# A change to a kernel

A Trainium2 kernel in raw Bass. Each change is traced through the code before it is run; then its result is given, and at the end why.

## The inputs

From the reference program:

~~~python
kernel_name = 'mk_seq_preln_d4_jaxref_r8_6b16f7'
~~~

The reference program's inputs, by name, type and shape:

~~~text
L0_attn_x: float32 [8, 512, 128]
L0_attn_Wq: float32 [128, 128]
L0_attn_Wk: float32 [128, 64]
L0_attn_Wv: float32 [128, 64]
L0_attn_memory: float32 [64, 64]
L0_attn_memory_norm: float32 [64]
L0_attn_memory_weight: float32 [1]
L0_ffn_gate_v: float32 [8, 128]
L0_ffn_gate_g: float32 [8]
L0_ffn_gate_b: float32 [8]
L0_ffn_w1_v: float32 [8, 512, 128]
L0_ffn_w1_g: float32 [8, 512]
L0_ffn_b1: float32 [8, 512]
L0_ffn_w2_v: float32 [8, 128, 512]
L0_ffn_w2_g: float32 [8, 128]
L0_ffn_b2: float32 [8, 128]
L1_attn_qK: float32 [128, 128]
L1_attn_qV: float32 [128, 128]
L1_attn_kK: float32 [128, 128]
L1_attn_kV: float32 [128, 128]
L1_attn_vK: float32 [128, 128]
L1_attn_vV: float32 [128, 128]
L1_attn_pK: float32 [128, 128]
L1_attn_pV: float32 [128, 128]
L1_attn_fK: float32 [512, 128]
L1_attn_fV: float32 [512, 128]
L1_ffn_Wg: float32 [128, 6]
L1_ffn_bg: float32 [6]
L1_ffn_W1: float32 [6, 128, 256]
L1_ffn_b1: float32 [6, 256]
L1_ffn_W2: float32 [6, 256, 128]
L1_ffn_b2: float32 [6, 128]
L2_attn_fw_in_w: float32 [512, 128]
L2_attn_fw_conv_w: float32 [256, 1, 4]
L2_attn_fw_conv_b: float32 [256]
L2_attn_fw_xproj_w: float32 [40, 256]
L2_attn_fw_dt_w: float32 [256, 8]
L2_attn_fw_dt_b: float32 [256]
L2_attn_fw_Alog: float32 [256, 16]
L2_attn_fw_Dp: float32 [256]
L2_attn_fw_out_w: float32 [128, 256]
L2_attn_bw_in_w: float32 [512, 128]
L2_attn_bw_conv_w: float32 [256, 1, 4]
L2_attn_bw_conv_b: float32 [256]
L2_attn_bw_xproj_w: float32 [40, 256]
L2_attn_bw_dt_w: float32 [256, 8]
L2_attn_bw_dt_b: float32 [256]
L2_attn_bw_Alog: float32 [256, 16]
L2_attn_bw_Dp: float32 [256]
L2_attn_bw_out_w: float32 [128, 256]
L2_attn_proj_w: float32 [128, 256]
L2_attn_proj_b: float32 [128]
L2_attn_ln_w: float32 [128]
L2_attn_ln_b: float32 [128]
L2_ffn_gate_W: float32 [128, 8]
L2_ffn_W1: float32 [8, 128, 64]
L2_ffn_b1: float32 [8, 64]
L2_ffn_W2: float32 [8, 64, 128]
L2_ffn_b2: float32 [8, 128]
L2_ffn_Ws1: float32 [128, 64]
L2_ffn_bs1: float32 [64]
L2_ffn_Ws2: float32 [64, 128]
L2_ffn_bs2: float32 [128]
L2_ffn_route_scale: float32 []
L3_attn_Wq: float32 [128, 128]
L3_attn_Wk: float32 [128, 128]
L3_attn_Wv: float32 [128, 128]
L3_ffn_gate_w: float32 [16, 128]
L3_ffn_expert_bias: float32 [16]
L3_ffn_w_gate: float32 [16, 128, 128]
L3_ffn_w_up: float32 [16, 128, 128]
L3_ffn_w_down: float32 [16, 128, 128]
L3_ffn_shared_gate_w: float32 [128, 128]
L3_ffn_shared_up_w: float32 [128, 128]
L3_ffn_shared_down_w: float32 [128, 128]
~~~

## The kernel

This version passes the check below. Parts that the changes do not touch are left out, as marked.

~~~python
from contextlib import ExitStack
import concourse.bass as bass
from concourse import mybir
F32 = mybir.dt.float32
BF16 = mybir.dt.bfloat16
ALU = mybir.AluOpType
ACT = mybir.ActivationFunctionType
AX = mybir.AxisListType
P = 128
NB = 8
L = 512
T = NB * L
NT = T // P
TC = L // P
D = 128
# ... lines 16 to 23 left out
    def __init__(self, eng, sem, base=0):
        self.eng, self.sem, self.value = eng, sem, base
# ... lines 26 to 31 left out
def stage_setup(nc, S, inp, fs):
    pending, clears = S.pending, S.clears
    S.pending, S.clears, S.n_cleared = [], [], len(clears)
    with nc.Block() as block:
# ... lines 36 to 54 left out
        def _(pool):
            for buf in clears:
                nc.gpsimd.memset(buf[:, :], 0.0).then_inc(S.cleared, 1)
            nc.gpsimd.memset(S.ident[:, :], 0.0).then_inc(S.setup_step, 1)
# ... lines 59 to 73 left out
def layer_norm(nc, S, src, dst, finish=None):
# ... lines 75 to 77 left out
    S.pending, S.clears, S.primes = [], [], []
# ... lines 79 to 81 left out
    with ExitStack() as ctx:
# ... lines 83 to 105 left out
        def _(pe):
# ... lines 107 to 128 left out
            nc.tensor.transpose(turned[:, :], parts[:, :], S.ident[:, :]).then_inc(S.ln_turned, 1)
# ... lines 130 to 185 left out
def gates(nc, S, f, h):
    E, EG, K, kind = f.E, f.EG, f.K, f.kind
    with ExitStack() as ctx:
# ... lines 189 to 212 left out
        def _(pe):
            pe.wait_ge(f.loaded, 16 * f.n_loads)
# ... lines 215 to 229 left out
        def _(act):
# ... lines 231 to 233 left out
            if kind == "softmax":
                act.wait_ge(f.shifted_done, 1)
                nc.scalar.activation(score[:, :, :], score[:, :, :], ACT.Exp).then_inc(f.score_done, 1)
            for c in range(NB):
                act.wait_ge(f.turned_done, c + 1)
                nc.scalar.activation(f.gates_b[:, c * L:(c + 1) * L],
                                     turned[:, c % 2, :, :].rearrange("p t n -> p (t n)"),
                                     ACT.Copy).then_inc(f.turned_copied, 1)
# ... lines 242 to 297 left out
def experts(nc, S, f, h):
    U, R, LAG = len(f.units), 4, 2
    gated = f.units[0].up is not None
# ... lines 301 to 308 left out
    with ExitStack() as ctx:
# ... lines 310 to 362 left out
        def _(dve):
# ... lines 364 to 374 left out
            with dve.Fori(0, NB) as c:
# ... lines 376 to 390 left out
                nc.vector.tensor_tensor(S.x[:, chunk(c)], S.x[:, chunk(c)], y[:, :], ALU.add).then_inc(f.added, 1)
def normalise_weights(nc, S, f):
    E, HT = f.E, 4
    with ExitStack() as ctx:
# ... lines 395 to 404 left out
        def _(act):
            act.wait_ge(f.loaded, 16 * f.n_loads)
# ... lines 407 to 431 left out
        def _(dve):
# ... lines 433 to 442 left out
            nc.vector.tensor_tensor(w2, w2, norm2[:, :].rearrange("p (e o d) -> p e o d", e=E, o=1)
                                    .to_broadcast([P, E, HT, D]), ALU.mult).then_inc(f.prep_done, 1)
# ... lines 445 to 463 left out
    s, sem = State(), S.sem
# ... lines 465 to 487 left out
    S.at = s
    S.setup_primes += [(s.maxed, 3), (s.exp_done, 2), (s.pv_done, 2), (s.evacuated, 2)]
def attend(nc, S, a):
# ... lines 491 to 493 left out
    with ExitStack() as ctx:
# ... lines 495 to 515 left out
        if a.causal:
            SPAN = [[(0, 0, L), (L, P, L - P)], [(0, 2 * P, 2 * P), (2 * P, 3 * P, P)]]
        else:
            SPAN = [[(0, 0, L), (L, 0, L)]] * 2
# ... lines 520 to 541 left out
        def _(sp):
# ... lines 543 to 566 left out
            def body(b, A, B, k):
                first = isinstance(b, int) and b == 0
# ... lines 569 to 655 left out
        def _(pe):
# ... lines 657 to 678 left out
            def scores_of_keys(bb, w, j, k):
# ... lines 680 to 685 left out
                for kt in range(2):
                    col, first, wide = SPAN[kp][kt]
# ... lines 688 to 694 left out
            def products(bb, w, k, kt):
# ... lines 696 to 702 left out
                col, first, wide = SPAN[kp][kt]
# ... lines 704 to 742 left out
        def _(act):
# ... lines 744 to 750 left out
            def evacuate(bb, g):
# ... lines 752 to 754 left out
                nc.scalar.activation(pv_sb[g % 2][:, :], pv[:, :], ACT.Copy).then_inc(s.evacuated, 1)
# ... lines 756 to 805 left out
    s, sem = State(), S.sem
# ... lines 807 to 813 left out
    S.pj = s
    S.setup_primes += [(s.copied, 3), (s.q_parts, 2), (s.k_parts, 2), (s.stored[0], STORES), (s.stored[1], STORES)]
def layer0_project(nc, S, inp, a):
    s, sem = S.pj, S.sem
# ... lines 818 to 820 left out
    loaded, prepared, ready = sem("m0_loaded"), sem("m0_prepared"), sem("m0_ready")
    KV = a.KVH * DH
    with ExitStack() as ctx:
# ... lines 824 to 840 left out
        def _(sp):
            sp.dma_start(wq[:, :], inp["L0_attn_Wq"]).then_inc(loaded, 16)
            sp.dma_start(wkv[:, 0:KV], inp["L0_attn_Wk"]).then_inc(loaded, 16)
            sp.dma_start(wkv[:, KV:], inp["L0_attn_Wv"]).then_inc(loaded, 16)
            sp.dma_start(S.w_mem[:, :], across(inp["L0_attn_memory_weight"], 1)).then_inc(loaded, 16)
            sp.wait_ge(ready, 1)
            for g in range(2):
                sp.dma_start(mem[KV * g:KV * g + KV, KV * g:KV * g + KV], inp["L0_attn_memory"]).then_inc(loaded, 16)
                sp.dma_start(norm[KV * g:KV * g + KV, :],
                             inp["L0_attn_memory_norm"].rearrange("(p o) -> p o", o=1)).then_inc(loaded, 16)
# ... lines 851 to 866 left out
        def _(pe):
            pe.wait_ge(loaded, 16 * 8)
            pe.wait_ge(prepared, 2)
# ... lines 870 to 896 left out
        def _(act):
            act.wait_ge(loaded, 16 * 8)
            nc.scalar.activation(S.w_mem[:, :], S.w_mem[:, :], ACT.Sigmoid).then_inc(prepared, 1)
            with act.Fori(0, NB // 2) as i:
                for k in range(2):
# ... lines 902 to 904 left out
                    nc.scalar.activation(qf[k][:, :], q_ps[:, :], ACT.Copy).then_inc(s.copied, 1)
                    act.wait_ge(s.projected, 3 * c + 2)
                    act.wait_ge(s.k_parts, c + 1)
                    nc.scalar.activation(kf[k][:, :], k_ps[0:KV, :], ACT.Copy).then_inc(s.copied, 1)
                    act.wait_ge(s.projected, 3 * c + 3)
                    act.wait_ge(s.stored[k], STORES // 2 * (c - k) + STORES)
                    nc.scalar.activation(vf[k][:, :, :], v_ps[:, :, 0:KV], ACT.Copy).then_inc(s.copied, 1)
# ... lines 912 to 928 left out
        def _(dve):
# ... lines 930 to 935 left out
            dve.wait_ge(prepared, 1)
            dve.wait_ge(ready, 4)
            nc.vector.tensor_scalar(S.w_dot[:, :], S.w_mem[:, :], -1.0, 1.0, ALU.mult, ALU.add)
            nc.vector.tensor_scalar(norm_w[:, :], norm_w[:, :], norm[:, 0:1], None, ALU.mult).then_inc(prepared, 1)
# ... lines 940 to 947 left out
            def elu(c, base):
                chain = Chain(dve, s.q_step, base)
                dve.wait_ge(expd, c + 1)
                chain(nc.vector.tensor_scalar(sg[:, :], e[:, :], -1.0, 1.0, ALU.mult, ALU.add))
                chain(nc.vector.reciprocal(sg[:, :], sg[:, :]))
                chain(nc.vector.tensor_tensor(sg[:, :], e[:, :], sg[:, :], ALU.mult))
                nc.vector.scalar_tensor_tensor(out=sg[:, :], in0=sg[:, :], scalar=2.0, in1=high[:, :],
                                               op0=ALU.mult, op1=ALU.add).then_inc(sigma, 1)
            def merge(c, base):
# ... lines 957 to 960 left out
                nc.vector.scalar_tensor_tensor(out=S.x[:, chunk(c)], in0=inv[:, :], scalar=S.w_mem[:, 0:1],
                                               in1=S.x[:, chunk(c)], op0=ALU.mult, op1=ALU.add).then_inc(merged, 1)
# ... lines 963 to 973 left out
def combine(nc, S, a, dst, weight=None):
    sem, nm = S.sem, a.name
# ... lines 976 to 978 left out
    with ExitStack() as ctx:
# ... lines 980 to 1008 left out
        def _(dve):
            dve.wait_ge(den_loaded, 16)
            nc.vector.reciprocal(den[:, :], den[:, :]).then_inc(inverse, 1)
            for b in range(NB):
# ... lines 1013 to 1017 left out
                else:
# ... lines 1019 to 1021 left out
                    nc.vector.scalar_tensor_tensor(out=to, in0=num[:, b % 4, :], scalar=weight, in1=to,
                                                   op0=ALU.mult, op1=ALU.add).then_inc(multiplied, 1)
# ... lines 1024 to 1029 left out
    s, sem = State(), S.sem
# ... lines 1031 to 1041 left out
    S.pt = s
    S.setup_primes += [(s.expd, 2), (s.turned, 4), (s.taken, 2), (s.summed, 2), (s.merged, 1)]
def pattention(nc, S, name, src, keys, values, groups, a=None, merge=None):
# ... lines 1045 to 1049 left out
    first = [sum(groups[:g]) for g in range(ng)]
# ... lines 1051 to 1055 left out
    with ExitStack() as ctx:
# ... lines 1057 to 1117 left out
        def _(pe):
            if s.loaded_count:
                pe.wait_ge(s.loaded, s.loaded_count)
            with pe.Fori(0, NB // 2) as i:
                for u in range(10):
# ... lines 1123 to 1129 left out
                    if u >= 2:
# ... lines 1131 to 1133 left out
                        for n in range(nt):
                            last = nc.tensor.transpose(tp[:, v % 2, n * P:(n + 1) * P], prob[:, v % 4, n, :],
                                                       S.ident[:, :])
# ... lines 1137 to 1160 left out
        def _(act):
            with act.Fori(0, NB // 2) as i:
                for u in range(10):
                    if u < 8:
                        act.wait_ge(s.negated, tile(i, u) + 1)
                        act.wait_ge(s.turned, tile(i, u) + 1)
                        for g in range(ng):
                            last = nc.scalar.activation(
                                prob[:, u % 4, first[g]:first[g] + groups[g], :],
                                sc[:, u % 2, first[g] * P:(first[g] + groups[g]) * P].rearrange("p (n m) -> p n m", m=P),
                                ACT.Exp, bias=neg[:, u % 4, g:g + 1], scale=scale,
                                accum_out=total[:, u % 4, g:g + 1])
                        last.then_inc(s.expd, 1)
                    if u >= 2:
# ... lines 1175 to 1179 left out
                        nc.scalar.activation(turned[k][:, :, (v % 4) * P:(v % 4 + 1) * P],
                                             tp[:, v % 2, 0:nt * P].rearrange("p (n m) -> p n m", m=P),
                                             ACT.Copy).then_inc(s.taken, 1)
                        if v % 4 == 3 and a is not None:
# ... lines 1184 to 1186 left out
                            nc.scalar.activation(qf[k][:, :], outs[0][:, :], ACT.Copy).then_inc(pj.copied, 1)
                            act.wait_ge(pj.projected, 3 * (pc + c) + 2)
                            act.wait_ge(pj.k_parts, pc + c + 1)
                            nc.scalar.activation(kf[k][:, :], outs[1][:, :], ACT.Copy).then_inc(pj.copied, 1)
                            act.wait_ge(pj.projected, 3 * (pc + c) + 3)
                            act.wait_ge(pj.stored[k], s0 + STORES * i + STORES)
                            nc.scalar.activation(vf[k][:, :], outs[2][:, :], ACT.Copy).then_inc(pj.copied, 1)
        @block.vector
        def _(dve):
# ... lines 1196 to 1202 left out
            def norm(i, u):
# ... lines 1204 to 1206 left out
                for g in range(ng):
                    p = prob[:, u % 4, first[g]:first[g] + groups[g], :]
# ... lines 1209 to 1228 left out
def layer1_attention(nc, S, inp):
    a = new_attention(nc, S, "a1", 16, True)
    s = S.pt
    with ExitStack() as ctx:
# ... lines 1233 to 1237 left out
        s.loaded = S.sem("a1_loaded")
        loads = [(keys[:, 0:P], inp["a1_qKT"]), (keys[:, P:2 * P], inp["a1_kKT"]), (keys[:, 2 * P:], inp["a1_vKT"]),
# ... lines 1240 to 1242 left out
        S.pending += [(dst, src, s.loaded) for dst, src in loads]
        s.loaded_count = 16 * len(loads)
# ... lines 1245 to 1248 left out
        def merge_inner(dve, c, y):
            nc.vector.tensor_tensor(g[:, chunk(c)], S.h[:, chunk(c)], y[:, :], ALU.add).then_inc(s.merged, 1)
# ... lines 1251 to 1253 left out
        def merge_outer(dve, c, y):
            nc.vector.tensor_tensor(g[:, chunk(c)], g[:, chunk(c)], y[:, :], ALU.add).then_inc(s.merged, 1)
            dve.wait_ge(s.merged, s.merged_base + c + 2)
            nc.vector.tensor_tensor(S.x[:, chunk(c)], S.x[:, chunk(c)], g[:, chunk(c)], ALU.add)
# ... lines 1258 to 1260 left out
         (-1.43055840539456, 2.7158022586526567), (-2.329466773006516, 0.4346164918572432))
LOG1P_SCALE = 0.0051261021233726485
def layer2_mamba(nc, S, inp):
    sem = S.sem
    INNER, STATES, RANK, TAPS = 2 * D, 16, D // 16, 4
    H2 = INNER // P
# ... lines 1267 to 1278 stand in the diff
            cols = {}
            width = 0
            for name, n in (("in", 2 * INNER), ("xproj", H2 * (96 + RANK)), ("out", H2 * D), ("dt_b", H2),
                            ("conv_b", H2), ("Dp", H2), ("Alog", H2 * STATES)):
                cols[name] = (width, width + n)
                width += n
            pack = [si(f"pack{d}", [P, width]) for d in range(2)]
            def w(d, name):
                lo, hi = cols[name]
                return pack[d][:, lo:hi]
            taps = [si(f"taps{d}", [P, TAPS, INNER]) for d in range(2)]
            dt_w = [si(f"dt_w{d}", [96 + RANK, INNER]) for d in range(2)]
            diag = [si(f"diag{d}", [P, H2, P]) for d in range(2)]
            neg_a = [si(f"neg_a{d}", [P, H2 * STATES]) for d in range(2)]
            capped_a = [si(f"capped_a{d}", [P, H2, STATES]) for d in range(2)]
# ... lines 1294 to 1299 left out
            decay = si("decay", [P, 4, H2, L])
            g = si("g", [P, 8, H2, L])
            du_s, pd = si("du_s", [P, H2, L]), si("pd", [P, 2, H2, L])
            gated, o = si("gated", [P, H2, L]), si("o", [P, 2, L])
            bank = inner.enter_context(nc.psum_tensor("a2_bank", [P, 2, L], F32))
            y = inner.enter_context(nc.psum_tensor("a2_y", [P, H2, L], F32))
# ... lines 1306 to 1344 stand in the diff
            dpre_done, soft_read, soft_done = sem("a2_dpre_done"), sem("a2_soft_read"), sem("a2_soft_done")
            squared, multiplied = sem("a2_squared"), sem("a2_multiplied")
            delta_done, du_done, dve_step = sem("a2_delta_done"), sem("a2_du_done"), sem("a2_dve_step")
            decay_done = sem("a2_decay_done")
            du_pooled, pd_done = sem("a2_du_pooled"), sem("a2_pd_done")
            drive_done, scanned, g_done, g_used = (sem(f"a2_{n}") for n in ("drive_done", "scanned", "g_done", "g_used"))
            y_done, gated_done, o_summed, o_done, p_summed, p_done = (
                sem(f"a2_{n}") for n in ("y_done", "gated_done", "o_summed", "o_done", "p_summed", "p_done"))
            STEPS_DVE = 5
            def wait(eng, s, value):
                if not isinstance(value, int) or value > 0:
                    eng.wait_ge(s, value)
            def h_of(b, off=0, n=L):
                return S.h[:, bass.ds(b * L + off, n)]
            def out_of(b):
                return h_of(b)
            def pe_gate_sum(U, d, n):
                nc.tensor.wait_ge(g_done, STATES * U + n + 1)
                if n == 0:
                    wait(nc.tensor, gated_done, U)
                for k in range(H2):
                    last = nc.tensor.matmul(y[:, k, :], S.ident[:, :], g[:, n % 8, k, :], start=(n == 0), stop=False)
                last.then_inc(g_used, 1)
                if n == STATES - 1:
# ... lines 1369 to 1381 stand in the diff
                    last = nc.tensor.matmul(bank[:, 0, :], proj[:, d, :], o[:, d, :], start=(d == 0), stop=(d == 1))
                last.then_inc(p_summed, 1)
            def pe_conv(b, d, k, taps_now=tuple(reversed(range(TAPS)))):
                for j in taps_now:
                    shift = TAPS - 1 - j
                    n = L - shift
                    dst, src = (bank[:, k, shift:L], h_of(b, 0, n)) if d == 0 else (bank[:, k, 0:n], h_of(b, shift, n))
                    last = nc.tensor.matmul(dst, taps[d][:, j, k * P:(k + 1) * P], src,
                                            start=(j == TAPS - 1), stop=(j == 0))
                if taps_now[-1] == 0:
                    last.then_inc(conv_done, 1)
            def pe_z(b, d, V):
                for n, k in enumerate((1, 0)):
                    nc.tensor.wait_ge(u_done, 2 * V + n + 1)
                    nc.tensor.matmul(bank[:, k, :], pack[d][:, INNER + k * P:INNER + (k + 1) * P], h_of(b),
                                     start=True, stop=True).then_inc(z_done, 1)
            def pe_xproj(d, V):
                nc.tensor.wait_ge(sz_done, 2 * V + 1)
                for k in range(H2):
                    lo = cols["xproj"][0] + k * (96 + RANK)
                    last = nc.tensor.matmul(bank[0:96 + RANK, 1, :], pack[d][:, lo:lo + 96 + RANK], u[:, d, k, :],
                                            start=(k == 0), stop=(k == H2 - 1))
                last.then_inc(xproj_done, 1)
            def pe_dpre(d, V):
                nc.tensor.wait_ge(sz_done, 2 * V + 2)
                nc.tensor.wait_ge(xp_copied, V + 1)
                for k in range(H2):
                    nc.tensor.matmul(bank[:, k, :], dt_w[d][96:, k * P:(k + 1) * P], xp[96:, :],
                                     start=True, stop=True).then_inc(dpre_done, 1)
            def pe_unit(b, d, first, last_unit, ahead=True, projects=True):
                U = 2 * b + d
                nb, nd = (b, 1) if d == 0 else (b + 1, 0)
                for n in range(STATES):
                    if n == 0 and d == 1 and projects:
                        pe_project(b - 1, U - 2)
                    if n in (2, 3) and not last_unit:
                        if n == 2:
                            nc.tensor.wait_ge(soft_read, 2 * U + 1)
                            wait(nc.tensor, o_done, U - 1)
                            wait(nc.tensor, p_done, b - 1 if d == 0 else b)
                        pe_conv(nb, nd, 0, (3, 2) if n == 2 else (1, 0))
                    if n >= LAG:
                        pe_gate_sum(U, d, n - LAG)
                    elif not first:
                        pe_gate_sum(U - 1, 1 - d, STATES - LAG + n)
                    if not last_unit:
                        if n == 4:
                            pe_z(nb, nd, U + 1)
                        if n == 5:
                            pe_xproj(nd, U + 1)
                        if n == 6:
                            pe_dpre(nd, U + 1)
# ... lines 1434 to 1440 stand in the diff
                        pe_conv(b + 1, d, 1, (3, 2) if n == 14 else (1, 0))
            def act_silu(d, V, between=lambda: None):
                wait(nc.scalar, y_done, V - 1)
                for n, k in enumerate((1, 0)):
                    nc.scalar.wait_ge(conv_done, 2 * V + n + 1)
                    nc.scalar.activation(u[:, d, k, :], bank[:, k, :], ACT.Silu, bias=w(d, "conv_b")[:, k:k + 1]
                                         ).then_inc(u_done, 1)
                between()
                for n, k in enumerate((1, 0)):
                    nc.scalar.wait_ge(z_done, 2 * V + n + 1)
                    nc.scalar.activation(sz[:, d, k, :], bank[:, k, :], ACT.Silu).then_inc(sz_done, 1)
            def act_copy_xproj(V):
                nc.scalar.wait_ge(xproj_done, V + 1)
                wait(nc.scalar, rows_stored, 16 * V)
                wait(nc.scalar, dpre_done, 2 * V)
                nc.scalar.activation(xp[:, :], bank[0:96 + RANK, 1, :], ACT.Copy).then_inc(xp_copied, 1)
            def act_soft(d, V):
                wait(nc.scalar, delta_done, V)
                for k in range(H2):
                    nc.scalar.wait_ge(dpre_done, 2 * V + k + 1)
                    nc.scalar.activation(soft_t[:, k, :], bank[:, k, :], ACT.Abs, bias=w(d, "dt_b")[:, k:k + 1])
                    nc.scalar.activation(soft_r[:, k, :], bank[:, k, :], ACT.Relu, bias=w(d, "dt_b")[:, k:k + 1]
                                         ).then_inc(soft_read, 1)
                nc.scalar.wait_ge(soft_read, 2 * V + 2)
                nc.scalar.activation(soft_t[:, :, :], soft_t[:, :, :], ACT.Exp, scale=-1.0).then_inc(soft_done, 1)
                nc.scalar.wait_ge(soft_done, V + 1)
            def act_square(V, q):
                wait(nc.scalar, multiplied, len(LOG1P) * V + q)
                nc.scalar.activation(bank[:, :, :], soft_t[:, :, :], ACT.Square, bias=shifts[:, q:q + 1]
                                     ).then_inc(squared, 1)
            def act_decay(U, d, n):
                wait(nc.scalar, scanned, H2 * (STATES * U + n - 3))
                for k in range(H2):
# ... lines 1474 to 1479 stand in the diff
                nc.scalar.activation(du[:, :, :], du_s[:, :, :], ACT.Copy).then_inc(du_done, 1)
            def act_drive(U, d, m):
                i, s = BY_POOL.index(m), STATES * U + m
                nc.scalar.wait_ge(pd_done, len(BY_POOL) * U + i + 1)
                for k in range(H2):
                    nc.scalar.wait_ge(scanned, H2 * (s - 1) + k + 1)
                    nc.scalar.activation(drive[:, k, :], pd[:, (len(BY_POOL) * d + i) % 2, k, :], ACT.Copy
                                         ).then_inc(drive_done, 1)
            def act_unit(b, d, first, last_unit, projects=True):
                U = 2 * b + d
                nd = 1 - d
                nc.scalar.wait_ge(delta_done, U + 1)
                for n in range(STATES):
                    if n == 0:
                        act_decay(U, d, 0)
                    if n < STATES - 1:
                        act_decay(U, d, n + 1)
                    if n in COPY_AT:
                        act_drive(U, d, COPY_AT[n])
                    if n == 6 and last_unit:
                        act_drive(U, d, 6)
                    if n == 2 and d == 1 and projects:
                        nc.scalar.wait_ge(p_summed, b)
# ... lines 1503 to 1508 stand in the diff
                    if n == 7:
                        act_copy_xproj(U + 1)
                    if n == 8:
                        act_soft(nd, U + 1)
                    if 9 <= n < 9 + len(LOG1P):
# ... lines 1514 to 1519 stand in the diff
                    nc.vector.wait_ge(soft_done, V + 1)
                else:
                    nc.vector.wait_ge(multiplied, len(LOG1P) * V + q)
                nc.vector.scalar_tensor_tensor(bank[:, :, :] if q == len(LOG1P) - 1 else delta[:, d, :, :],
                                               bank[:, :, :], LOG1P[q][1],
                                               soft_t[:, :, :] if q == 0 else delta[:, d, :, :], ALU.add, ALU.mult
                                               ).then_inc(multiplied, 1)
            def dve_delta(d, V):
                chain = Chain(nc.vector, dve_step, STEPS_DVE * V)
                nc.vector.wait_ge(multiplied, len(LOG1P) * (V + 1))
                chain(nc.vector.scalar_tensor_tensor(delta[:, d, :, :], bank[:, :, :], LOG1P_SCALE, soft_r[:, :, :],
                                                     ALU.mult, ALU.add))
# ... lines 1532 to 1535 left out
                nc.vector.tensor_tensor(capped_a[d][:, :, :], neg_a[d][:, :].rearrange("p (k n) -> p k n", k=H2),
                                        peak[:, :, :].to_broadcast([P, H2, STATES]), ALU.max).then_inc(delta_done, 1)
            def dve_drive(U, n):
                s, pair = STATES * U + n, n // 2
# ... lines 1540 to 1545 left out
                for k in range(H2):
                    wait(nc.vector, scanned, H2 * (s - 1) + k + 1)
                    nc.vector.tensor_tensor(drive[:, k, :], du[:, k, :], spread[:, pair % 4, n % 2, :], ALU.mult
                                            ).then_inc(drive_done, 1)
            def dve_scan(U, d, n):
                s = STATES * U + n
                nc.vector.wait_ge(decay_done, s + 1)
                wait(nc.vector, g_used, s - 7)
                way = slice(None) if d == 0 else slice(None, None, -1)
                for k in range(H2):
                    nc.vector.wait_ge(drive_done, H2 * s + k + 1)
                    nc.vector.tensor_tensor_scan(g[:, n % 8, k, way], decay[:, n % 4, k, way],
                                                 drive[:, k, way], 0.0, ALU.mult, ALU.add).then_inc(scanned, 1)
            def dve_gated(U, d):
# ... lines 1560 to 1569 stand in the diff
                for n in range(STATES):
                    dve_drive(U, n)
# ... lines 1572 to 1579 stand in the diff
                        dve_factor(nd, U + 1, n - 9)
                    if n == 8 + len(LOG1P):
                        dve_delta(nd, U + 1)
            def pool_drive(U, d, m):
                i, pair = BY_POOL.index(m), m // 2
                if i == 0:
                    nc.gpsimd.wait_ge(du_pooled, U + 1)
                nc.gpsimd.wait_ge(spread_loaded[pair % 4], 16 * (2 * U + pair // 4 + 1))
                if i >= 2:
                    nc.gpsimd.wait_ge(drive_done, H2 * (STATES * U + BY_POOL[i - 2] + 1))
                else:
                    wait(nc.gpsimd, drive_done, H2 * (STATES * (U - 1) + BY_POOL[i - 2] + 1))
                nc.gpsimd.tensor_tensor(pd[:, (len(BY_POOL) * d + i) % 2, :, :], du_s[:, :, :],
                                        spread[:, pair % 4, m % 2:m % 2 + 1, :].to_broadcast([P, H2, L]),
                                        ALU.mult).then_inc(pd_done, 1)
            def pool_du(V, d):
                nc.gpsimd.wait_ge(delta_done, V + 1)
                nc.gpsimd.wait_ge(u_done, 2 * V + 2)
                wait(nc.gpsimd, pd_done, len(BY_POOL) * V)
                wait(nc.gpsimd, du_done, V)
                nc.gpsimd.tensor_tensor(du_s[:, :, :], delta[:, d, :, :], u[:, d, :, :], ALU.mult).then_inc(du_pooled, 1)
            def pool_unit(b, d, last_unit=False):
# ... lines 1602 to 1605 left out
                for n in range(STATES):
                    s, pair = STATES * U + n, n // 2
                    if n == STATES - 3 and not last_unit:
# ... lines 1609 to 1612 left out
                    nc.gpsimd.tensor_tensor(g[:, n % 8, :, :], g[:, n % 8, :, :],
                                            spread[:, pair % 4, 2 + n % 2:3 + n % 2, :].to_broadcast([P, H2, L]),
# ... lines 1615 to 1617 left out
            def sp_unit(b, d):
                U = 2 * b + d
                nc.sync.wait_ge(xp_copied, U + 1)
                wait(nc.sync, g_done, STATES * (U - 1))
                nc.sync.dma_start(bc_rows[d], xp[0:2 * STATES, :]).then_inc(rows_stored, 16)
                nc.sync.wait_ge(rows_stored, 16 * (U + 1))
                for pair in range(STATES // 2):
                    wait(nc.sync, g_done, STATES * U + 2 * pair - 6)
                    nc.sync.dma_start(spread[:, pair % 4, :, :].rearrange("p r n -> p (r n)"),
                                      bc_rows[d, 4 * pair:4 * pair + 4, :].rearrange("(o r) n -> o (r n)", o=1)
                                      .to_broadcast([P, 4 * L])).then_inc(spread_loaded[pair % 4], 16)
# ... lines 1629 to 1632 left out
                    sp_unit(b, 0)
                    sp_unit(b, 1)
            @block.tensor
            def _(pe):
                pe_conv(0, 0, 1)
                pe_conv(0, 0, 0)
                pe_z(0, 0, 0)
# ... lines 1640 to 1645 stand in the diff
                with pe.Fori(0, NB - 2) as i:
                    pe_unit(i + 1, 0, False, False)
                    pe_unit(i + 1, 1, False, False)
                pe_unit(NB - 1, 0, False, False, False)
# ... lines 1650 to 1662 stand in the diff
                act_unit(0, 0, True, False)
                act_unit(0, 1, False, False, False)
                with act.Fori(0, NB - 2) as i:
                    act_unit(i + 1, 0, False, False)
# ... lines 1667 to 1679 stand in the diff
                    dve_unit(b, 0, False, False)
                    dve_unit(b, 1, False, False)
# ... lines 1682 to 1688 stand in the diff
                pool_unit(0, 0)
                pool_unit(0, 1)
                with pool.Fori(0, NB - 2) as i:
                    pool_unit(i + 1, 0)
                    pool_unit(i + 1, 1)
                pool_unit(NB - 1, 0)
                pool_unit(NB - 1, 1, True)
        def finish(dve, c):
            nc.vector.scalar_tensor_tensor(S.x[:, chunk(c)], S.h[:, chunk(c)], small[:, 1:2], S.x[:, chunk(c)],
                                           ALU.mult, ALU.add).then_inc(stepped, 1)
            dve.wait_ge(stepped, c + 1)
            nc.vector.tensor_scalar(S.x[:, chunk(c)], S.x[:, chunk(c)], small[:, 2:3], None, ALU.add)
        layer_norm(nc, S, S.h, S.h, finish)
def layer3_attention(nc, S, inp):
    sem = S.sem
    scale = float(D) ** -0.5
    with ExitStack() as ctx:
# ... lines 1706 to 1710 left out
        loaded, h_copied, projected, copied = sem("a3_loaded"), sem("a3_h"), sem("a3_projected"), sem("a3_copied")
        cleared = sem("a3_cleared")
        with ExitStack() as inner:
            hc = [inner.enter_context(nc.sbuf_tensor(f"a3_hc{k}", [P, L], F32)) for k in range(2)]
            bank = inner.enter_context(nc.psum_tensor("a3_bank", [P, 6, L], F32))
            block = inner.enter_context(nc.Block())
            @block.sync
            def _(sp):
                for w, name in ((wq, inp["a3_WqT"]), (wk, inp["a3_WkT"]), (wv, inp["a3_WvT"])):
                    sp.dma_start(w[:, :], name).then_inc(loaded, 16)
# ... lines 1721 to 1730 left out
            def _(pe):
                pe.sem_inc(projected, 6)
                pe.wait_ge(loaded, 48)
                with pe.Fori(0, NB // 2) as i:
                    for k in range(2):
                        c = 2 * i + k
                        pe.wait_ge(copied, 3 * c + 1)
                        nc.tensor.matmul(bank[:, 3 * k, :], wq[:, :], S.h[:, chunk(c)], start=True, stop=True
# ... lines 1739 to 1741 left out
                        for j in range(TC):
                            last = nc.tensor.matmul(bank[:, 3 * k + 1, j * P:(j + 1) * P], hc[k][:, j::TC], wk[:, :],
# ... lines 1744 to 1746 left out
                        for t in range(TC):
                            last = nc.tensor.matmul(bank[:, 3 * k + 2, t * P:(t + 1) * P],
# ... lines 1749 to 1751 left out
            def _(act):
                act.sem_inc(copied, 6)
                with act.Fori(0, NB // 2) as i:
                    for k in range(2):
                        c = 2 * i + k
                        for n, dst in enumerate((q, km, v)):
                            act.wait_ge(projected, 3 * c + 6 + n + 1)
                            nc.scalar.activation(dst[:, bass.ds(c, 1), :].rearrange("p o n -> p (o n)"),
                                                 bank[:, 3 * k + n, :], ACT.Copy).then_inc(copied, 1)
# ... lines 1761 to 1764 left out
        with ExitStack() as inner:
# ... lines 1766 to 1770 left out
            def over_batches(col, w):
                return col[:, 0:w].rearrange("p (o w) -> p o w", o=1).to_broadcast([P, NB, w])
            @block.tensor
            def _(pe):
                for n, (j, s0, w) in enumerate(units):
# ... lines 1776 to 1782 left out
            def _(act):
                for n, (j, s0, w) in enumerate(units):
                    act.wait_ge(centred, n + 1)
                    nc.scalar.activation(e[:, n % 2, :, 0:w], e[:, n % 2, :, 0:w], ACT.Exp, scale=scale).then_inc(expd, 1)
            @block.vector
            def _(dve):
# ... lines 1789 to 1798 left out
                def divide(n):
# ... lines 1800 to 1803 left out
                    chain(nc.vector.tensor_reduce(total[:, 0:w], e[:, n % 2, :, 0:w].rearrange("p b w -> p w b"),
                                                  AX.X, ALU.add))
# ... lines 1806 to 1821 left out
        with ExitStack() as inner:
# ... lines 1823 to 1835 left out
            def _(dve):
                for b in range(NB):
                    dve.wait_ge(summed, b + 1)
                    nc.vector.tensor_tensor(S.x[:, b * L:(b + 1) * L], S.x[:, b * L:(b + 1) * L], y[:, b % 4, :],
                                            ALU.add).then_inc(added, 1)
# ... lines 1841 to 1846 left out
def new_mixture(S, name, kind, E, EG, K, func, units, factor=1.0, prep_steps=0):
    sem = S.sem
    f = Mixture()
    f.name, f.kind, f.E, f.EG, f.K, f.func, f.factor, f.prep_steps = name, kind, E, EG, K, func, factor, prep_steps
    f.loaded = sem(f"{name}_loaded")
# ... lines 1852 to 1872 left out
def across(src, n, lo=0):
    return src[lo:lo + n].rearrange("(o n) -> o n", o=1).to_broadcast([P, n])
def load(S, f, dst, src):
    f.n_loads += 1
    S.pending.append((dst, src, f.loaded))
def load_b2(S, f, b2, src, E, shared=None):
# ... lines 1879 to 1884 left out
def mixture_0(S, inp, sb):
# ... lines 1886 to 1898 left out
    load(S, f, g2[:, :], across(inp["f0_g2"], E * D))
    load(S, f, rg[:, :], across(inp["L0_ffn_gate_g"], E))
    load(S, f, rb[:, :], across(inp["L0_ffn_gate_b"], E))
# ... lines 1902 to 1907 left out
def mixture_1(S, inp, sb):
# ... lines 1909 to 1917 left out
    load(S, f, rb[:, :], across(inp["L1_ffn_bg"], E))
# ... lines 1919 to 1922 left out
def mixture_2(S, inp, sb):
# ... lines 1924 to 1937 left out
    load(S, f, scale[:, :], across(inp["f2_route_scale"], 1))
# ... lines 1939 to 1943 left out
def mixture_3(S, inp, sb):
# ... lines 1945 to 1952 left out
    load(S, f, rb[:, :], across(inp["L3_ffn_expert_bias"], E))
# ... lines 1954 to 1965 left out
def build(nc, inp, out, stages):
    S = State()
    with ExitStack() as ctx:
        def sb(name, shape, dt=F32):
            return ctx.enter_context(nc.sbuf_tensor(name, shape, dt))
        def sem(name):
            handle = nc.alloc_semaphore(name=name)
            handles.append(handle)
            return handle
        handles = []
        S.sem = sem
        S.pending, S.clears, S.primes, S.setup_primes = [], [], [], []
        S.ln_calls = 0
        S.x = sb("x", [D, T])
        S.h = sb("h", [D, T])
        S.ones, S.mean_w, S.eps = sb("ones", [P, P]), sb("mean_w", [P, P]), sb("eps", [P, 1])
        S.ident, S.ident_b = sb("ident", [P, P]), sb("ident_b", [P, P], BF16)
        S.sel, S.sel_pair = sb("sel", [96, SELW, P], BF16), sb("sel_pair", [96, 4, P], BF16)
        S.x_loaded, S.setup_step, S.cleared = sem("x_loaded"), sem("setup_step"), sem("cleared")
        S.stored, S.passed = sem("stored"), sem("passed")
        S.ln_mean, S.ln_centered, S.ln_squared, S.ln_var = (sem(f"ln_{n}") for n in ("mean", "centered", "squared", "var"))
        S.ln_std, S.ln_rstd, S.ln_rows, S.ln_spread = (sem(f"ln_{n}") for n in ("std", "rstd", "rows", "spread"))
        S.ln_normed, S.ln_step, S.ln_turned = sem("ln_normed"), sem("ln_step"), sem("ln_turned")
        n_lasting = len(handles)
        first = ExitStack()
        def sb_first(name, shape, dt=F32):
            return first.enter_context(nc.sbuf_tensor(name, shape, dt))
# ... lines 1993 to 1996 left out
        S.w_mem, S.w_dot = sb("w_mem", [P, 1]), sb("w_dot", [P, 1])
# ... lines 1998 to 2007 left out
        first.close()
# ... lines 2009 to 2026 left out
        last = ExitStack()
# ... lines 2028 to 2052 left out
def lay_out(i):
# ... lines 2054 to 2080 left out
    def packed(w):
# ... lines 2082 to 2084 left out
        return np.concatenate([w("in_w").T, halves(bc), halves(w("out_w").T), halves(w("dt_b")),
                               halves(w("conv_b")), halves(w("Dp")), halves(w("Alog"))], axis=1)
# ... lines 2087 to 2108 left out
~~~

## The check

Each version is built for the chip and then run in the instruction-level simulator with its race detector on. The run must end, and the outputs must be finite and agree with the reference within bounds. A version can fail by a data race, a semaphore race, a deadlock, NaN or inf, wrong values, a read of memory that it has not written, or a refusal by the build. The simulator fills memory that was never written with NaN and refuses most reads of bytes that still belong to an earlier tile. The race detector takes semaphore waits and drains, with what follows from them, as order. Queue order serves between TensorE's matmuls and transposes, except in the row-tile case below; on another engine it does not order a compute instruction's write after an earlier compute instruction's read, whatever the distance. It also counts as data races, when nothing orders them, two engines on one PSUM bank and 32-partition quadrant, reads included; two matmuls from different row tiles of one tiling mode into one bank and quadrant; and two Pool instructions in which different Q7 cores both read or both write the same 16 partitions, the cores being counted from each operand's start partition. A wait on an engine's compute instruction covers its earlier compute instructions. Most reads of SBUF or PSUM bytes last written under another tensor's name are refused, padding included.

## Change 1, to the kernel above

~~~diff
--- before.py
+++ after.py
@@ -1267,12 +1267,13 @@
     UNITS = 2 * NB
     LAG = 3
     BY_POOL = (2, 4, 6, 8, 11, 13, 15)
-    COPY_AT = {3: 2, 5: 4, 8: 8, 11: 11, 14: 13, 15: 15}
+    COPY_AT = {3: 2, 5: 4, 7: 8, 11: 11, 14: 13, 15: 15}
     with ExitStack() as ctx:
         def sb(n, shape, dt=F32):
             return ctx.enter_context(nc.sbuf_tensor(f"a2_{n}", shape, dt))
         proj, small = sb("proj", [P, H2, D]), sb("small", [P, 3])
-        loaded, prepared, stepped, limited = (sem(f"a2_{n}") for n in ("loaded", "prepared", "stepped", "limited"))
+        loaded = [sem(f"a2_loaded{d}") for d in range(2)]
+        prepared, stepped, limited = (sem(f"a2_{n}") for n in ("prepared", "stepped", "limited"))
         with ExitStack() as inner:
             def si(n, shape, dt=F32):
                 return inner.enter_context(nc.sbuf_tensor(f"a2_{n}", shape, dt))
@@ -1306,39 +1307,42 @@
             du = inner.enter_context(nc.psum_tensor("a2_du", [P, H2, L], F32))
             drive = inner.enter_context(nc.psum_tensor("a2_drive", [P, H2, L], F32))
             bc_rows = nc.dram_tensor("a2_bc_rows", (2, 2 * STATES, L), F32).ap()
+            prepared_1 = sem("a2_prepared_1")
+            def loads(sp, d, pk, cv, dw):
+                sp.dma_start(pack[d][:, :], pk).then_inc(loaded[d], 16)
+                sp.dma_start(taps[d][:, :, :].rearrange("p j c -> p (j c)"), across(cv, TAPS * INNER)
+                             ).then_inc(loaded[d], 16)
+                sp.dma_start(dt_w[d][96:, :], dw).then_inc(loaded[d], 16)
+            def limit(d):
+                nc.vector.tensor_scalar(w(d, "Alog"), w(d, "Alog"), 88.0, None, ALU.min).then_inc(limited, 1)
+            def scale_weights(d):
+                nc.vector.tensor_tensor(
+                    taps[d][:, :, :], taps[d][:, :, :],
+                    w(d, "in")[:, 0:INNER].rearrange("p (o c) -> p o c", o=1).to_broadcast([P, TAPS, INNER]),
+                    ALU.mult)
+                for k in range(H2):
+                    last = nc.vector.tensor_scalar(diag[d][:, k, :], S.ident[:, :], w(d, "Dp")[:, k:k + 1], None, ALU.mult)
+                return last
             with nc.Block() as block:
                 @block.sync
                 def _(sp):
-                    for d, (pk, cv, dw) in enumerate(((inp["a2_fw_packT"], inp["a2_fw_convT"], inp["a2_fw_dtT"]),
-                                                      (inp["a2_bw_packT"], inp["a2_bw_convT"], inp["a2_bw_dtT"]))):
-                        sp.dma_start(pack[d][:, :], pk).then_inc(loaded, 16)
-                        sp.dma_start(taps[d][:, :, :].rearrange("p j c -> p (j c)"), across(cv, TAPS * INNER)
-                                     ).then_inc(loaded, 16)
-                        sp.dma_start(dt_w[d][96:, :], dw).then_inc(loaded, 16)
-                    sp.dma_start(proj[:, :, :].rearrange("p k c -> p (k c)"), inp["a2_projT"]).then_inc(loaded, 16)
-                    sp.dma_start(small[:, :], inp["a2_smallT"]).then_inc(loaded, 16)
+                    loads(sp, 0, inp["a2_fw_packT"], inp["a2_fw_convT"], inp["a2_fw_dtT"])
+                    loads(sp, 1, inp["a2_bw_packT"], inp["a2_bw_convT"], inp["a2_bw_dtT"])
+                    sp.dma_start(proj[:, :, :].rearrange("p k c -> p (k c)"), inp["a2_projT"]).then_inc(loaded[1], 16)
+                    sp.dma_start(small[:, :], inp["a2_smallT"]).then_inc(loaded[1], 16)
                 @block.vector
                 def _(dve):
                     for q, (shift, _) in enumerate(LOG1P):
                         nc.vector.memset(shifts[:, q:q + 1], shift)
-                    dve.wait_ge(loaded, 8 * 16)
-                    for d in range(2):
-                        nc.vector.tensor_scalar(w(d, "Alog"), w(d, "Alog"), 88.0, None, ALU.min).then_inc(limited, 1)
-                    for d in range(2):
-                        nc.vector.tensor_tensor(
-                            taps[d][:, :, :], taps[d][:, :, :],
-                            w(d, "in")[:, 0:INNER].rearrange("p (o c) -> p o c", o=1).to_broadcast([P, TAPS, INNER]),
-                            ALU.mult)
-                        for k in range(H2):
-                            nc.vector.tensor_scalar(diag[d][:, k, :], S.ident[:, :], w(d, "Dp")[:, k:k + 1], None,
-                                                    ALU.mult)
-                        dve.wait_ge(prepared, d + 1)
-                        nc.vector.tensor_scalar(neg_a[d][:, :], neg_a[d][:, :], -1.0, None, ALU.mult)
+                    dve.wait_ge(loaded[0], 3 * 16)
+                    limit(0)
+                    scale_weights(0)
+                    dve.wait_ge(prepared, 1)
+                    nc.vector.tensor_scalar(neg_a[0][:, :], neg_a[0][:, :], -1.0, None, ALU.mult)
                 @block.scalar
                 def _(act):
-                    act.wait_ge(limited, 2)
-                    for d in range(2):
-                        nc.scalar.activation(neg_a[d][:, :], w(d, "Alog"), ACT.Exp).then_inc(prepared, 1)
+                    act.wait_ge(limited, 1)
+                    nc.scalar.activation(neg_a[0][:, :], w(0, "Alog"), ACT.Exp).then_inc(prepared, 1)
             conv_done, u_done, z_done, sz_done = (sem(f"a2_{n}_done") for n in ("conv", "u", "z", "sz"))
             xproj_done, xp_copied, rows_stored = sem("a2_xproj_done"), sem("a2_xp_copied"), sem("a2_rows_stored")
             spread_loaded = [sem(f"a2_spread_loaded{r}") for r in range(4)]
@@ -1369,13 +1373,12 @@
                     for k in range(H2):
                         last = nc.tensor.matmul(y[:, k, :], diag[d][:, k, :], u[:, d, k, :], start=False, stop=True)
                     last.then_inc(y_done, 1)
-            def pe_out(U, d):
+            def pe_out(b, U, d):
                 nc.tensor.wait_ge(gated_done, U + 1)
                 for k in range(H2):
                     lo = cols["out"][0] + k * D
-                    last = nc.tensor.matmul(bank[:, 0, :], pack[d][:, lo:lo + D], gated[:, k, :],
-                                            start=(k == 0), stop=(k == H2 - 1))
-                last.then_inc(o_summed, 1)
+                    nc.tensor.matmul(bank[:, 0, :], pack[d][:, lo:lo + D], gated[:, k, :], start=(k == 0), stop=False)
+                nc.tensor.matmul(bank[:, 0, :], S.ident[:, :], h_of(b), start=False, stop=True).then_inc(o_summed, 1)
             def pe_project(b, U):
                 nc.tensor.wait_ge(o_done, U + 1)
                 for d in range(2):
@@ -1434,7 +1437,7 @@
                     if n == 13 and not first:
                         if not last_unit:
                             nc.tensor.wait_ge(dve_step, STEPS_DVE * (U + 1) + 1)
-                        pe_out(U - 1, 1 - d)
+                        pe_out(b if d == 1 else b - 1, U - 1, 1 - d)
                     if n in (14, 15) and ahead:
                         if n == 14:
                             nc.tensor.wait_ge(dve_step, STEPS_DVE * (U + 1) + 1)
@@ -1474,6 +1477,10 @@
                     last = nc.scalar.activation(decay[:, n % 4, k, :], delta[:, d, k, :], ACT.Exp,
                                                 scale=capped_a[d][:, k, n:n + 1])
                 last.then_inc(decay_done, 1)
+            def act_o(b, d, U):
+                nc.scalar.wait_ge(o_summed, U + 1)
+                wait(nc.scalar, p_summed, b)
+                nc.scalar.activation(o[:, d, :], bank[:, 0, :], ACT.Copy).then_inc(o_done, 1)
             def act_du(V):
                 nc.scalar.wait_ge(du_pooled, V + 1)
                 wait(nc.scalar, drive_done, H2 * (STATES * V - 1))
@@ -1503,6 +1510,8 @@
                         nc.scalar.activation(out_of(b - 1), bank[:, 0, :], ACT.Identity, bias=small[:, 0:1]
                                              ).then_inc(p_done, 1)
                     if last_unit:
+                        if n == STATES - 1:
+                            act_o(b, 0, U - 1)
                         continue
                     if n == 6:
                         act_silu(nd, U + 1, lambda: act_drive(U, d, 6))
@@ -1514,6 +1523,8 @@
                         act_square(U + 1, n - 9)
                     if n == STATES - 1:
                         act_du(U + 1)
+                        if not first:
+                            act_o(b if d == 1 else b - 1, nd, U - 1)
             def dve_factor(d, V, q):
                 nc.vector.wait_ge(squared, len(LOG1P) * V + q + 1)
                 if q == 0:
@@ -1560,10 +1571,6 @@
                 nc.vector.wait_ge(y_done, U + 1)
                 wait(nc.vector, o_summed, U)
                 nc.vector.tensor_tensor(gated[:, :, :], y[:, :, :], sz[:, d, :, :], ALU.mult).then_inc(gated_done, 1)
-            def dve_o(b, d, U):
-                nc.vector.wait_ge(o_summed, U + 1)
-                wait(nc.vector, p_summed, b)
-                nc.vector.tensor_tensor(o[:, d, :], bank[:, 0, :], h_of(b), ALU.add).then_inc(o_done, 1)
             def dve_unit(b, d, first, last_unit):
                 U = 2 * b + d
                 nd = 1 - d
@@ -1572,8 +1579,6 @@
                     dve_scan(U, d, n)
                     if n == 2 and not first:
                         dve_gated(U - 1, nd)
-                    if n == STATES - 1 and not first:
-                        dve_o(b if d == 1 else b - 1, nd, U - 1)
                     if last_unit:
                         continue
                     if 9 <= n < 9 + len(LOG1P):
@@ -1640,6 +1645,8 @@
                 pe_xproj(0, 0)
                 pe_dpre(0, 0)
                 pe.wait_ge(dve_step, 1)
+                pe.wait_ge(loaded[1], 5 * 16)
+                pe.wait_ge(prepared_1, 1)
                 pe_conv(0, 1, 1)
                 pe_unit(0, 0, True, False)
                 pe_unit(0, 1, False, False, True, False)
@@ -1650,13 +1657,16 @@
                 pe_unit(NB - 1, 1, False, True, False)
                 for n in range(STATES - LAG, STATES):
                     pe_gate_sum(UNITS - 1, 1, n)
-                pe_out(UNITS - 1, 1)
+                pe.wait_ge(o_done, UNITS - 1)
+                pe_out(NB - 1, UNITS - 1, 1)
                 pe_project(NB - 1, UNITS - 1)
             @block.scalar
             def _(act):
                 act_silu(0, 0)
                 act_copy_xproj(0)
                 act_soft(0, 0)
+                act.wait_ge(limited, 2)
+                nc.scalar.activation(neg_a[1][:, :], w(1, "Alog"), ACT.Exp).then_inc(prepared, 1)
                 for q in range(len(LOG1P)):
                     act_square(0, q)
                 act_du(0)
@@ -1667,13 +1677,20 @@
                     act_unit(i + 1, 1, False, False)
                 act_unit(NB - 1, 0, False, False)
                 act_unit(NB - 1, 1, False, True)
+                act_o(NB - 1, 1, UNITS - 1)
                 act.wait_ge(p_summed, NB)
                 nc.scalar.activation(out_of(NB - 1), bank[:, 0, :], ACT.Identity, bias=small[:, 0:1]).then_inc(p_done, 1)
             @block.vector
             def _(dve):
+                dve.wait_ge(loaded[1], 5 * 16)
+                limit(1)
+                scale_weights(1).then_inc(prepared_1, 1)
                 for q in range(len(LOG1P)):
                     dve_factor(0, 0, q)
                 dve_delta(0, 0)
+                dve.wait_ge(prepared, 2)
+                nc.vector.tensor_scalar(neg_a[1][:, :], neg_a[1][:, :], -1.0, None, ALU.mult).then_inc(prepared_1, 1)
+                dve.wait_ge(prepared_1, 2)
                 dve_unit(0, 0, True, False)
                 dve_unit(0, 1, False, False)
                 for b in range(1, NB - 1):
@@ -1682,7 +1699,6 @@
                 dve_unit(NB - 1, 0, False, False)
                 dve_unit(NB - 1, 1, False, True)
                 dve_gated(UNITS - 1, 1)
-                dve_o(NB - 1, 1, UNITS - 1)
             @block.gpsimd
             def _(pool):
                 pool_du(0, 0)
~~~

### Trace

1. Hunks in order.
 - `COPY_AT`: state 8's `act_drive` moves from n=8 to n=7. `loaded` becomes `loaded[0]` and `loaded[1]`.
 - Set-up block: `loads`, `limit`, `scale_weights` and `prepared_1` appear. Only direction 0 is prepared there (pack, taps, dt_w, diag, neg_a).
 - `pe_out(b, U, d)`: a third matmul, S.ident by `h_of(b)`, goes into `bank[:, 0, :]`.
 - `act_o` replaces `dve_o`: ACT copies bank 0 to `o[:, d, :]` and increments `o_done`.
 - Main block: direction 1's preparation moves to the heads of the PE, ACT and DVE streams. PE gains `wait_ge(o_done, UNITS - 1)` at the tail.

2. Load counts. `loads(sp, 0, ...)` issues three DMAs on `loaded[0]`; DVE waits for 48. `loaded[1]` receives three plus `proj` and `small`, which is 80, and both waiters use `5 * 16`. Each wait is for its semaphore's full total, as the Trainium skill asks of a DMA semaphore in the DMA page, so partial increments cannot satisfy it.

3. First block. `limit(0)` brings `limited` to 1. ACT waits for 1 and writes `neg_a[0]`, giving `prepared` 1. DVE waits for that before its in-place negation. PE's d=0 reads of `pack[0]`, `taps[0]` and `dt_w[0]` follow the block's end, after DVE waited on all three loads. The block exit is the same boundary that already separated scaled taps from PE's convolutions, with no other wait between them.

4. Who reads direction-1 data before it has landed?
 - PE: until `dve_step` 1 it runs `pe_conv(0, 0, ...)`, `pe_z(0, 0, 0)`, `pe_xproj(0, 0)` and `pe_dpre(0, 0)`, all d=0. It then waits `loaded[1]` 80 and `prepared_1` 1 before `pe_conv(0, 1, 1)`. The increment sits on the last `diag[1]` instruction, so it covers the earlier taps multiply. `proj`, `dt_w[1]` and `pack[1]` are covered by the 80.
 - ACT: `w(1, "Alog")` is read after `limited` 2, which follows DVE's wait for 80. That also covers the later biases `conv_b`, `dt_b` and `small[:, 0:1]`.
 - DVE waits for 80 itself.

5. Could this prologue deadlock? DVE waits loads, does `limit(1)` and the scaling, then `dve_factor(0, 0, 0)` waits `squared` 1. ACT does silu, copy and soft (needing only PE's d=0 work), waits `limited` 2, increments `prepared` to 2, then squares. DVE's `prepared` 2 comes after `dve_delta`, long satisfied. PE waits `dve_step` 1, which DVE reaches after its factors. No cycle. `neg_a[1]` is negated, and `prepared_1` 2 is awaited before `dve_unit`, whose `dve_delta(1, 1)` reads it. `prepared_1` has two increments, both from DVE in sequence, so the wait for 1 cannot be met by the wrong one.

6. `pe_out` operands. S.ident and S.h are F32, as are `pack` and `gated`; S.ident is already stationary against F32 in `pe_gate_sum`. L=512 F32 fills exactly one 2 KiB bank. Flags run start for k=0, then none, then stop on the third: one group, with no other matmul in bank 0 between. The identity is symmetric, so the sum equals the old bank plus h. `gated` is overwritten only after `o_summed`, which is now on the last matmul.

7. Is `h_of(b)` still the residual then? `out_of(b)` is the same memory. For U=2b (d=0), n=13 adds h of b-1. That batch's projection happens in unit (b, 1) at n=0, and ACT writes `out_of(b - 1)` there at n=2 after `p_summed` b. A PE instruction later than the read gives that increment, so the overwrite follows. For d=1, b's h is added before its projection. The batch index `b if d == 1 else b - 1` agrees with U-1.

8. Bank 0 after `pe_out`. In unit U, PE writes it at n=13 after `dve_step` 5(U+1)+1, when DVE has finished reading the bank. Convolutions at n=14 and 15 use k=1, the other bank. ACT reads bank 0 at n=15 and gives `o_done` U. The next writer is unit U+1: at n=2 it waits `o_done` (U+1)-1 = U. When unit U+1 has d=1, `pe_project` at n=0 waits `o_done` (U+1-2)+1 = U. Both hold.

9. Last unit, U=15 (UNITS is 16). Convolutions are skipped, so does `pe_out` of 14 at n=13 collide with ACT's read of the projection at n=2? `pe_gate_sum` of state 10 waits `g_done`, which needs scan 10, hence decay 10 from ACT at n=9, later than that read. Closed. `act_o(7, 0, 14)` then gives `o_done` 15. The tail waits `o_done` 15 before `pe_out(7, 15, 1)`, supplying the order formerly given by `dve_o` preceding `dve_gated` on DVE. `act_o(7, 1, 15)` gives 16, which `pe_project(7, 15)` waits for.

10. The `o` buffer. `act_o(b, d, U)` waits `p_summed` b, meaning batch b-1's projection has read both halves. For (b, 0) it runs in unit (b, 1) at n=15, after the projection at n=0. For b=0 the wait is skipped and nothing has read `o`.

11. Removed DVE waits: `o_summed` and `p_summed`. `dve_gated` keeps its own `o_summed` wait. `sz` reuse: ACT's sz write at n=6 follows decay 7, which waits scan 4, behind `dve_gated` at n=2. No reliance on `dve_o` appears.

12. Does ACT stall for ever at n=15? `act_o` needs PE n=13: gate sum 10, `dve_step` and `gated_done` U, none needing a later ACT instruction. For U=1, these are state 10 of unit 1, 11 and 1.

13. `COPY_AT` 7:8. `act_drive(8)` waits scan 7, which needs decay 7 (issued at n=6) and drive 7 by DVE. `g_used` for scan 7 is 16U, finished by PE at n=2. `pd` for 8 (i=3) waits drive 4, issued at ACT n=5; the spread for pair 4 waits `g_done` 16U+2. None depends on `act_copy_xproj(U+1)`, now behind it. Pool's exact issue point is left out, but scan 7 and drive 8 precede Pool's state-8 product on `g`. Drive increments remain ordered by the scans.

14. Weighing: no fault was found. The riskiest new access is ACT reading bank 0 late in a unit, closed by `wait(nc.tensor, o_done, U - 1)` and the tail's `pe.wait_ge(o_done, UNITS - 1)`. SBUF does not grow; two more semaphores are named, with a total that the printed lines do not give. The forecast is that the version passes.

Verdict before the run: it passes the check (chance of passing: 84 in 100).

### Result

The version passed the check. It also gave the right result on a Trainium2 chip.

## Why change 1 passed

A near version failed with a data race:

~~~text
PsumBankConflict: PSUM bank conflict (core 0): PE WRITE(a2_bank) and the earlier Activation READ(a2_bank) both use PSUM bank 0, partitions 0-31, and nothing orders them: the earlier instruction is Activation instruction #2341 and engine PE is only synchronized with Activation instructions through #2340.
Prior Instruction I-17106 : ACT Activation wait:S[a2_p_summed]>=7 out=[dt.float32@a2_o_set:[[1024, 128], [1, 512]]] in=[dt.float32@a2_bank_set:[[1024, 128], [1, 512]], 0, 1, 0] func=ActivationFunctionType.Copy  update:S[a2_o_done]++1
[cut]
~~~

From that version to this one:

~~~diff
--- before.py
+++ after.py
@@ -1658,4 +1658,5 @@
                 for n in range(STATES - LAG, STATES):
                     pe_gate_sum(UNITS - 1, 1, n)
+                pe.wait_ge(o_done, UNITS - 1)
                 pe_out(NB - 1, UNITS - 1, 1)
                 pe_project(NB - 1, UNITS - 1)
~~~

The easiest place to break is bank 0 of `a2_bank` at the tail. In the last unit `act_o(b, 0, U - 1)` has U - 1 = 14, so ACT copies `bank[:, 0, :]` and raises `o_done` to 15. PE then starts `pe_out(NB - 1, UNITS - 1, 1)`, which overwrites that bank. Its own wait, `gated_done` 16, comes from DVE. Before the change DVE ran `dve_o` ahead of the last `dve_gated`, so that wait covered the bank read too; with the read on ACT it no longer does. `pe.wait_ge(o_done, UNITS - 1)` waits for 15 and restores the order.

The near version differs by that line alone. Its message names a PE write against an ACT Copy with `S[a2_p_summed]>=7`, which fits `act_o(7, 0, 14)`; the PE write is likely the first matmul of the tail's `pe_out`. PE was synchronized only through #2340, the instruction before the read #2341.

Inside the units, `wait(nc.tensor, o_done, U - 1)` and `pe_project`'s `o_done` wait hold the same order. The rule, that two engines on one bank and quadrant need a wait, stands in the message and in the Trainium skill's PSUM page. The near version on a chip: not run.

The trace in hindsight. The forecast was right. Step 9 decided it: it names `pe.wait_ge(o_done, UNITS - 1)` as replacing the order that `dve_o` before `dve_gated` gave, which is what the near version's message shows missing. Step 8's `o_done` counts recompute.

Step 11 is false in "decay 7, which waits scan 4": `H2 * (STATES * U + n - 3)` at n=7 is the count through state 3, so it is scan 3. That still follows `dve_gated` at n=2, and the conclusion stands.

Step 13 says Pool's issue point is left out. The pass settles that doubt and the deadlock questions of steps 5 and 12.

To carry over. When a PSUM read moves from one engine to another, check every later matmul that overwrites that bank, the code after the loop included: a wait on the old engine's next instruction no longer covers the read.
